# A change to a kernel

A Trainium2 kernel in Tile. Each change is traced through the code before it is run; then its result is given, and at the end why.

## The inputs

From the reference program:

~~~python
kernel_name = 'mk_recurrent_d2_jaxref_r8_9585d6'
~~~

The reference program's inputs, by name, type and shape:

~~~text
L0_attn_x: float32 [4, 512, 128]
L0_attn_Wq: float32 [128, 1024]
L0_attn_Wk: float32 [128, 1024]
L0_attn_Wv: float32 [128, 1024]
L0_attn_Wo: float32 [1024, 128]
L0_attn_betas: float32 [1, 16, 1, 64]
L0_attn_memory0: float32 [1, 16, 64, 64]
L0_attn_z0: float32 [1, 16, 1, 64]
L0_ffn_Wr: float32 [128, 8]
L0_ffn_Wg: float32 [8, 128, 64]
L0_ffn_Wu: float32 [8, 128, 64]
L0_ffn_Wd: float32 [8, 64, 128]
L0_ffn_Sg: float32 [128, 128]
L0_ffn_Su: float32 [128, 128]
L0_ffn_Sd: float32 [128, 128]
L0_ffn_expert_bias: float32 [8]
L1_attn_Wq: float32 [128, 128]
L1_attn_bq: float32 [128]
L1_attn_Wk: float32 [128, 128]
L1_attn_bk: float32 [128]
L1_attn_Wv: float32 [128, 128]
L1_attn_bv: float32 [128]
L1_attn_Wo: float32 [128, 128]
L1_attn_bo: float32 [128]
L1_attn_phase_modulators: float32 [16, 16]
L1_attn_interference_weights: float32 [16]
L1_ffn_wg1: float32 [128, 32]
L1_ffn_bg1: float32 [32]
L1_ffn_wg2: float32 [32, 8]
L1_ffn_w_in: float32 [8, 128, 256]
L1_ffn_w_out: float32 [8, 256, 128]
~~~

## The kernel

This version passes the check below. Parts that the changes do not touch are left out, as marked.

~~~python
import math
from contextlib import ExitStack
from types import SimpleNamespace
import numpy as np
import concourse.bass as bass
import concourse.tile as tile
from concourse import bass_isa, mybir
from concourse.masks import make_identity
from concourse._compat import with_exitstack
F32 = mybir.dt.float32
I32 = mybir.dt.int32
BF16 = mybir.dt.bfloat16
# ... lines 13 to 16 left out
PSUM = bass.MemoryType.PSUM
P = 128
B, S, D = 4, 512, 128
# ... lines 20 to 60 left out
class Kernel:
# ... lines 62 to 244 left out
        half, t = (pool.tile([P, n], F32, name=f"{w}{name}") for w in ("half", "newt"))
# ... lines 246 to 252 left out
        for _ in range(3):
# ... lines 254 to 256 left out
    def norm_scale(self, mv, rstd, tiles, root=True):
# ... lines 258 to 279 left out
        bufs = 4 if self.four else 3
# ... lines 281 to 291 left out
        for at in range(0, 96, 32):
# ... lines 293 to 380 left out
                at = pool.tile([P, 4, 2, NE], F32, name=name("at", b), tag="at", bufs=2)
# ... lines 382 to 470 left out
    def attn0(self, xnT, g0, stack, between):
# ... lines 472 to 618 left out
        def attend(n):
# ... lines 620 to 631 left out
            both = pool.tile([P, 2, 2, 4], F32, name=f"rd{n}", tag="rd")
            sums = both[:, 0]
            self.vec1(nc.vector.tensor_scalar_max(sums, heads(ps)[:, :, :, DK], SUM_MIN / 2))
            t = pool.tile([P, 4, 2, DK], F32, name=f"t2{n}", tag="t2")
            divided(ps, over(t), both[:, 1], sums)
            self.vec1(nc.vector.tensor_tensor(self.sums0, both, self.sums0, ALU.max))
# ... lines 638 to 729 left out
    def begin_ffn1(self, pool, psum, layer, rooms=False):
# ... lines 731 to 736 left out
        xnT, acc, xn, hid, out = {}, {}, {}, {}, {}
# ... lines 738 to 745 left out
            before = pool.tile([P, P], BF16, name="before")
# ... lines 747 to 831 left out
            at = pool.tile([P, 4, 2, NE], F32, name=name("at", b), tag="at", bufs=2)
# ... lines 833 to 853 left out
        def down(b, e):
            h, eo = out[b, e], narrow("eo", b, e)
            if e == 0:
                acc[b] = self.of_batch("g", layer, b)
# ... lines 858 to 863 left out
            for k in range(4):
                w = gw[:, b * 4 + k, e : e + 1]
                if e == 0:
                    self.vec1(v.tensor_scalar_mul(acc[b][:, k, :], eo[:, k, :], w))
                else:
                    self.vec1(v.scalar_tensor_tensor(
                        acc[b][:, k, :], eo[:, k, :], w, acc[b][:, k, :], ALU.mult, ALU.add
# ... lines 871 to 936 left out
        def fetch(b, at, n=1):
            if at == 0:
                acc[b] = self.of_batch("g", layer, b)
                got[b] = acc[b], (
# ... lines 941 to 949 left out
        def joined(b, part):
# ... lines 951 to 954 left out
            else:
                self.vec1(v.tensor_add(acc[b], *got[b]))
# ... lines 957 to 959 left out
        )}, xnT=xnT, acc=acc)
    def ffn1(self, first, between, begun=False):
        late = None
        steps = [(b, e) for b in range(B) for e in range(NE)]
        if begun:
# ... lines 965 to 967 left out
        for at, (b, e) in enumerate(steps):
            up, down = (first.up2, first.down2) if begun and b else (first.up, first.down)
            if not begun or 0 < at < len(steps) - 1:
# ... lines 971 to 979 left out
    def gate1(self, pool, acc, name):
        t = pool.tile([P, 4, D], F32, name=f"th{name}", tag="pr1", bufs=2)
        self.act1(t, acc, AF.Tanh, scale=0.5)
        self.pool1(self.nc.gpsimd.tensor_scalar(t, t, 0.5, 0.5, ALU.mult, ALU.add))
        self.pool1(self.nc.gpsimd.tensor_mul(acc, acc, t))
# ... lines 985 to 1002 left out
        of = {}
# ... lines 1004 to 1022 left out
        one, n3 = place[:, 0:1], SCALE1**3
# ... lines 1024 to 1038 left out
        of = self.heads1(pool, keep)
# ... lines 1040 to 1046 left out
        row = pool.tile([n, 1], F32, name="row")
# ... lines 1048 to 1085 left out
        ps = psum.tile([P, 2, WL * H1], F32, name="ownp", tag="t")
# ... lines 1087 to 1348 left out
        at = VALUES + (k * H1 + h) * STRIP - 9 * slot
# ... lines 1350 to 1356 left out
        src, row, full = now["table"], 4 * S, 8 * S
# ... lines 1358 to 1374 left out
        two = slice(2 * half, 2 * half + 2)
# ... lines 1376 to 1378 left out
        v, two = self.nc.vector, slice(2 * half, 2 * half + 2)
# ... lines 1380 to 1388 left out
    def bank1(self, b, mm):
        now, psum = self.now1[b], self.a1p
        def pe():
            out = [
                psum.tile([P, S], F32, name=f"b1_{b}_{mm}_{o}", tag="mix", bufs=2)
# ... lines 1394 to 1410 left out
    def sums1(self, b, mm):
        psum = self.a1p
        def pe():
            ps = psum.tile([P, S], F32, name=f"den{b}_{mm}", tag="mix", bufs=2)
# ... lines 1415 to 1423 left out
        def rest(ps):
            t = self.inv1[b, mm] = self.a1.tile([P, S], F32, name=f"inv{b}_{mm}", tag="inv", bufs=1)
            def inverse(half):
                self.vec1(self.nc.vector.reciprocal(t[:, half], ps[:, half]))
            if b == B - 1:
                return inverse(slice(0, S))
            inverse(slice(0, S // 2))
            return lambda: inverse(slice(S // 2, S))
        return pe, rest
    def quotients1(self, b, mm, x):
        psum = self.a1p
        def pe():
            out = []
            for o in range(2):
                ps = psum.tile([P, S], F32, name=f"mix{b}_{mm}_{x}_{o}", tag="mix", bufs=2)
                rows = slice(o * 64, o * 64 + 64)
                self.mm1(
                    ps, lhsT=self.to_mix[rows, x, mm].rearrange("p q r -> p (q r)"),
                    rhs=self.inv1[b, mm][rows], start=True, stop=True,
                )
                out.append(ps)
            return out
        def rest(out):
            for o in range(2):
                m = 2 * mm + o
                t = self.a1.tile([P, S], F32, name=f"pr{b}_{m}_{x}", tag=f"pr{x}", bufs=4 - 2 * x)
                self.vec1(self.nc.vector.tensor_mul(t, self.banks1[b, m, x], out[o]))
                if x == 0:
                    self.prod1[b, m] = t
                else:
                    self.pool1(
                        self.nc.gpsimd.tensor_add(self.prod1[b, m], self.prod1[b, m], t)
                    )
        return pe, rest
    def output1(self, b, g1):
        nc, psum = self.nc, self.a1p
        def pe():
            po = psum.tile([P, 4, D], F32, name=f"po1_{b}", tag="mix", bufs=2)
            for k in range(4):
                for m in range(4):
                    self.mm1(
                        po[:, k, :], lhsT=self.prod1[b, m][:, k * P : (k + 1) * P],
                        rhs=self.wo_rep[:, m], start=(m == 0), stop=(m == 3),
                    )
            return po
        def rest(po):
            y = self.a1.tile([P, 4, D], F32, name=f"y{b}", tag="pr1", bufs=2)
            self.vec1(nc.vector.tensor_tensor(y, po, bc(self.b1["o"], 1, 4), ALU.add))
            self.pool1(nc.gpsimd.tensor_mul(y, y, g1[b]))
            self.pool1(nc.gpsimd.tensor_add(y, y, self.x[:, b * 4 : b * 4 + 4, :]))
            for k in range(4):
                self.dma1(self.tiles_of(self.out, b * 4 + k), y[:, k])
        return pe, rest
    def large1(self, flag):
        nc, pool, bounds, nb = self.nc, self.a1, self.bounds, 2 * B * H1
        v = nc.vector
        every = pool.tile([P, nb + 2], F32, name="every", bufs=1)
        def first():
            self.vec1(v.tensor_reduce(bounds[:, nb : nb + 1], self.sums0[:, 0], AX.XY, ALU.max))
            self.vec1(v.tensor_reduce(
                bounds[:, nb + 1 : nb + 2], self.sums0[:, 1], AX.XY, ALU.max
            ))
            self.pool1(nc.gpsimd.partition_all_reduce(every, bounds, P, bass_isa.ReduceOp.max))
        def second():
            big = pool.tile([P, B * H1], F32, name="big", bufs=1)
            self.vec1(v.tensor_mul(big, every[:, 0 : B * H1], every[:, B * H1 : nb]))
            most = pool.tile([P, 1], F32, name="most")
            self.vec1(v.tensor_reduce(most, big, AX.X, ALU.max))
            large = pool.tile([P, 1], F32, name="large")
            self.vec1(v.tensor_reduce(large, every[:, 0 : B * H1], AX.X, ALU.max))
            bad = pool.tile([P, 4], F32, name="bad")
            for k, (value, limit) in enumerate((
                (most, (LIMIT / SCALE1) ** 2), (every[:, nb : nb + 1], SUM_MAX),
                (every[:, nb + 1 : nb + 2], 1.0 / SUM_MIN), (large, BIG),
            )):
                self.vec1(v.tensor_scalar(bad[:, k : k + 1], value, limit, None, ALU.is_gt))
            self.vec1(v.tensor_reduce(most, bad, AX.X, ALU.max))
            self.vec1(v.tensor_copy(flag, most))
        return first, second
    def end1(self, b, g1):
        nc, pool, psum = self.nc, self.a1, self.a1p
        v = nc.vector
        y = pool.tile([P, 4, D], F32, name="ye", tag="pr1", bufs=2)
        x = self.x[:, b * 4 : b * 4 + 4, :]
        self.pool1(nc.gpsimd.tensor_mul(y, g1[b], bc(self.b1["o"], 1, 4)))
        self.pool1(nc.gpsimd.tensor_add(y, y, x))
# ... lines 1510 to 1516 stand in the diff
            for k in range(4):
                self.mm1(
                    out[k // 2][:, k % 2, 0:D], lhsT=self.prod1[b, m][:, cols(k)],
                    rhs=self.wo_rep[:, m], start=(m == 0), stop=False,
                )
        def sums(j):
            for x in range(2):
                for half in range(2):
                    self.mm1(
                        den[half * 64 : half * 64 + 64, j],
                        lhsT=self.to_den[:, x, 3].rearrange("p q w -> p (q w)"),
                        rhs=self.banks1[b, 3, x][:, cols(2 * half + j)],
                        start=(x == 0), stop=(x == 1),
                    )
# ... lines 1531 to 1540 stand in the diff
                    rows = slice(half * 64, half * 64 + 64)
                    self.mm1(
# ... lines 1543 to 1548 stand in the diff
                        t[:, half, x], self.banks1[b, 3, x][:, cols(2 * half + j)], ps[half][:, x]
                    ))
        def output(k):
            po, t = out[k // 2][:, k % 2, 0:D], prods[k % 2][:, k // 2]
            for x in range(2):
                self.mm1(
                    po, lhsT=t[:, x], rhs=self.wo_rep[:, 3], start=False, stop=(x == 1),
                )
            r = pool.tile([P, D], F32, name=f"re{k}", tag="re", bufs=1)
            self.vec1(v.tensor_mul(r, po, g1[b][:, k]))
            self.vec1(v.tensor_add(y[:, k], r, y[:, k]))
            self.dma1(self.tiles_of(self.out, b * 4 + k), y[:, k])
# ... lines 1561 to 1567 stand in the diff
    def alone(self, b):
        self.alone1 = self.first1[0][:, 0].rearrange("p (m x r) -> p m x r", m=2, x=2)
        for half in range(2):
            for m in range(2):
                for x in range(2):
                    self.dma1(
                        self.alone1[half * 64 : half * 64 + 64, m, x],
                        self.to_mix[m * 64 : m * 64 + 64, x, 1].rearrange("p q r -> p (q r)"),
                    )
    def sums_alone(self, b):
        def pe():
            ps = self.a1p.tile([P, S], F32, name=f"dena{b}", tag="mix", bufs=2)
            for x in range(2):
                for half in range(2):
                    self.mm1(
                        ps[half * 64 : half * 64 + 64, 0 : S // 2],
                        lhsT=self.to_den[:, x, 2].rearrange("p q w -> p (q w)"),
                        rhs=self.banks1[b, 2, x][:, half * S // 2 : (half + 1) * S // 2],
                        start=(x == 0), stop=(x == 1),
                    )
            return ps
        def rest(ps):
            t = self.inv1[b, 2] = self.a1.tile([P, S], F32, name=f"inva{b}", tag="bank0", bufs=3)
            self.vec1(self.nc.vector.reciprocal(t[:, 0 : S // 2], ps[:, 0 : S // 2]))
        return pe, rest
    def quotients_alone(self, b):
        def pe():
            out = [
                self.a1p.tile([P, 2, S // 2], F32, name=f"mixa{b}_{half}", tag="mix", bufs=2)
                for half in range(2)
            ]
            for x in range(2):
                for half in range(2):
                    rows = slice(half * 64, half * 64 + 64)
                    self.mm1(
                        out[half][:, x], lhsT=self.alone1[rows, 0, x],
                        rhs=self.inv1[b, 2][rows, 0 : S // 2], start=True, stop=True,
                    )
            return out
        def rest(out):
            ts = [
                self.a1.tile([P, S], F32, name=f"pra{b}_{x}", tag=f"pr{x}", bufs=4 - 2 * x)
                for x in range(2)
            ]
            for half, ps in enumerate(out):
                at = slice(half * S // 2, (half + 1) * S // 2)
                for x in range(2):
                    self.vec1(self.nc.vector.tensor_mul(
                        ts[x][:, at], self.banks1[b, 2, x][:, at], ps[:, x]
                    ))
                self.pool1(self.nc.gpsimd.tensor_add(ts[0][:, at], ts[0][:, at], ts[1][:, at]))
            self.prod1[b, 2] = ts[0]
        return pe, rest
    def scores1(self, i, psum, tag, bufs):
        b, m, k = i // 16, i // 4 % 4, i % 4
        now = self.now1[b]
        out = [
            psum.tile([P, 2, S], F32, name=f"s{i}_{pair}", tag=tag, bufs=bufs)
            for pair in range(2)
        ]
        for r in range(4):
            rows = slice(r % 2 * HALF, r % 2 * HALF + HALF)
            self.mm1(
                out[r // 2][:, r % 2], lhsT=now["k", m][rows, r // 2, k * P : (k + 1) * P],
                rhs=now["q", m][rows, r // 2], start=True, stop=True,
            )
        return out
    def function1(self, i, f, src, place=None):
        out = []
        for pair in range(2):
            if place is not None:
                t = place[:, 2 * pair : 2 * pair + 2]
            else:
                t = self.a1.tile([P, 2, S], F32, name=f"e{f}_{i}_{pair}", tag=f"e{f}", bufs=4)
            if f == 0:
                self.act1(t, src[pair], AF.Exp, scale=SCALE1 * A)
            elif i and pair and i % 16 in RELIEVED[i // 16 == B - 1]:
                self.vec1(self.nc.vector.tensor_mul(t, src[pair], src[pair]))
            else:
                self.act1(t, src[pair], AF.Square)
# ... lines 1648 to 1655 left out
    def attn1(self, xnT, g1, rest):
# ... lines 1657 to 1660 left out
        ) as self.a1p:
# ... lines 1662 to 1666 left out
            def over_keys(i, f, ex):
                b, m, k = i // 16, i // 4 % 4, i % 4
                if k == 0 and f == 0:
                    accs[b, m] = psum.tile([P, S], F32, name=f"acc{b}_{m}", tag="acc", bufs=2)
# ... lines 1671 to 1718 left out
            for i in range(n):
# ... lines 1720 to 1738 left out
                chunks = [mixing(b, t)] + [
                    x for fb, at in ((b + 1, t), (b + 2, t - 16)) if fb < B
                    for x in self.prepared1(fb, xnT, psum, ("mix", 2)).get(at, [])
# ... lines 1742 to 1974 left out
    def head1(self, pool, psum, name, n, b, h, comb):
        nc = self.nc
        u, rows = h // 4, slice((h % 4) * 32, (h % 4) * 32 + D1)
        ps = psum.tile([P, S], F32, name=f"s{name}", tag="s")
# ... lines 1979 to 1982 left out
        acc = pool.tile([P, S], F32, name=f"acc{name}", tag="acc")
        for w0 in range(0, WL, WC):
# ... lines 1985 to 2005 left out
            for w in range(WC):
                if w0 + w == 0:
                    nc.vector.tensor_scalar_mul(acc, ex[:, w, :], den[:, w : w + 1])
                else:
                    nc.vector.scalar_tensor_tensor(
                        acc, ex[:, w, :], den[:, w : w + 1], acc, ALU.mult, ALU.add
                    )
        pt = psum.tile([P, 4, P], F32, name=f"pt{name}", tag="pt")
        for k in range(4):
            nc.tensor.transpose(pt[:, k, :], acc[:, k * P : (k + 1) * P], self.ident)
# ... lines 2016 to 2025 left out
    def run(self):
# ... lines 2027 to 2121 left out
        for b, at, then in ((2, 20, 33), (3, 28, 50)):
# ... lines 2123 to 2126 left out
        flag = self.attn1(first.xnT, first.acc, rest)
# ... lines 2128 to 2131 left out
    def run_any(self):
        tc = self.tc
        with tc.tile_pool(name="wf1c", bufs=1) as wf1:
# ... lines 2135 to 2142 left out
            ) as psum:
# ... lines 2144 to 2151 left out
                for b in range(B):
                    self.gate1(pool, first.acc[b], f"c{b}")
        with tc.tile_pool(name="keep", bufs=1) as keep:
# ... lines 2155 to 2158 left out
            self.attn1_any(first.acc)
# ... lines 2160 to 2183 left out
~~~

## The check

Each version is built for the chip and then run in the instruction-level simulator with its race detector on. The run must end, and the outputs must be finite and agree with the reference within bounds. A version can fail by a data race, a semaphore race, a deadlock, NaN or inf, wrong values, a read of memory that it has not written, or a refusal by the build. The simulator fills memory that was never written with NaN and refuses most reads of bytes that still belong to an earlier tile. Tile gives a tile its slot at its first write; tiles of one tag take their slots in the order in which the code first writes them, while other ready work may be reordered; a deadlock over slots is found when the kernel is built. The race detector takes semaphore waits and drains, with what follows from them, as order. Queue order serves between TensorE's matmuls and transposes, except in the row-tile case below; on another engine it does not order a compute instruction's write after an earlier compute instruction's read, whatever the distance. It also counts as data races, when nothing orders them, two engines on one PSUM bank and 32-partition quadrant, reads included; two matmuls from different row tiles of one tiling mode into one bank and quadrant; and two Pool instructions in which different Q7 cores both read or both write the same 16 partitions, the cores being counted from each operand's start partition. A wait on an engine's compute instruction covers its earlier compute instructions. Most reads of SBUF or PSUM bytes last written under another tensor's name are refused, padding included.

## Change 1, to the kernel above

~~~diff
--- before.py
+++ after.py
@@ -1510,7 +1510,7 @@
         den = psum.tile([P, 2, P], F32, name="dene", tag="acc", bufs=2)
         inv = pool.tile([P, 2, P], F32, name="inve", tag="inv", bufs=1)
         out = [psum.tile([P, 2, S], F32, name=f"oute{k}", tag="s", bufs=2) for k in range(2)]
-        prods = {}
+        prods, mixed = {}, {}
         def cols(k):
             return slice(k * P, (k + 1) * P)
         def begun(m):
@@ -1531,10 +1531,14 @@
         def inverse(j):
             self.vec1(v.reciprocal(inv[:, j], den[:, j]))
         def mix(j):
-            ps = [
-                psum.tile([P, 2, P], F32, name=f"mixe{j}_{half}", tag="mix", bufs=2)
-                for half in range(2)
-            ]
+            if j:
+                both = psum.tile([P, 2, 2, P], F32, name=f"mixe{j}", tag="acc", bufs=2)
+                ps = [both[:, half] for half in range(2)]
+            else:
+                ps = [
+                    psum.tile([P, 2, P], F32, name=f"mixe{j}_{half}", tag="mix", bufs=2)
+                    for half in range(2)
+                ]
             t = prods[j] = pool.tile([P, 2, 2, P], F32, name=f"pre{j}", tag="pr0", bufs=4)
             for x in range(2):
                 for half in range(2):
@@ -1543,6 +1547,9 @@
                         ps[half][:, x], lhsT=self.alone1[rows, 1, x], rhs=inv[rows, j],
                         start=True, stop=True,
                     )
+            mixed[j] = ps
+        def multiplied(j):
+            ps, t = mixed[j], prods[j]
             for half in range(2):
                 for x in range(2):
                     self.vec1(v.tensor_mul(
@@ -1561,7 +1568,7 @@
         alone, rest = self.quotients_alone(b)
         for f, k in (
             (begun, 0), (begun, 1), (sums, 0), (sums, 1), (inverse, 0), (lambda _: rest(alone()), 0),
-            (mix, 0), (inverse, 1), (begun, 2), (mix, 1),
+            (inverse, 1), (mix, 0), (multiplied, 0), (mix, 1), (begun, 2), (multiplied, 1),
             (output, 0), (output, 2), (output, 1), (output, 3),
         ):
             f(k)
~~~

### Trace

1. The diff, hunk by hunk.
- Hunk 1: adds the Python dict `mixed` beside `prods`. No memory.
- Hunk 2: in `mix(j)`, for j = 1 the two PSUM tiles `mixe1_0`, `mixe1_1` (tag "mix", bufs=2) become two views `both[:, 0]`, `both[:, 1]` of one tile `mixe1` of shape [P, 2, 2, P] F32, tag "acc", bufs=2. For j = 0 the allocation is as before.
- Hunk 3: `mix` ends after its matmuls and stores `ps` in `mixed[j]`; the four `tensor_mul` move to a new function `multiplied(j)`. Tile `pre{j}` (tag "pr0", bufs=4) is still declared in `mix` and is first written in `multiplied`.
- Hunk 4: the order becomes `inverse 1, mix 0, multiplied 0, mix 1, begun 2, multiplied 1`, in place of `mix 0, inverse 1, begun 2, mix 1`.

2. Size of the new tile. `both` holds 2 × 2 × 128 = 512 fp32 per partition, 2048 bytes, exactly one PSUM bank. Tag "acc" already holds `acc{b}_{m}` of [P, S] F32 = 512 × 4 = 2048 bytes and `dene` of 2 × 128 × 4 = 1024 bytes. The tag's slot stays at one bank, so PSUM does not grow. Each matmul output is 128 columns inside that bank, and F32 is a legal matmul output.

3. Byte layout of `both`, per partition: half 0, x 0 at 0–511; half 0, x 1 at 512–1023; half 1, x 0 at 1024–1535; half 1, x 1 at 1536–2047. All four pieces share the bank and cover all 128 partitions, quadrants 0 to 3.

4. The matmuls of `mix(1)`, run by hand. The lines are `rows = slice(half * 64, half * 64 + 64)` and `ps[half][:, x], lhsT=self.alone1[rows, 1, x], rhs=inv[rows, j]`, with `start=True, stop=True`.
- x 0, half 0: operands on partitions 0–63, output bytes 0–511.
- x 0, half 1: operands on partitions 64–127, output bytes 1024–1535.
- x 1, half 0: partitions 0–63, bytes 512–1023.
- x 1, half 1: partitions 64–127, bytes 1536–2047.
The contraction is 64 partitions, starting at 0 or 64. The Trainium skill, "TensorE: Matmul & The Clock Gate", says the row of the tile position follows the partition where `lhsT` and `rhs` start, and that matmuls in distinct row groups run concurrently. So half 0 and half 1 are two row tiles of one tiling mode: 64 rows, with an output of 128 partitions.

5. Does anything order the half 0 matmul against the half 1 matmul in the shared bank? They write disjoint bytes, and they read `alone1` and `inv` without writing them, so no data flows from one to the next. They are neighbours on the TensorE queue, and the check states that queue order does not serve across row tiles; it counts two matmuls from different row tiles of one tiling mode into one bank and quadrant as a data race. The Trainium skill, "PSUM — Partial Sum Buffer", states that different row tiles may not access one bank at the same time, that software must synchronise them, and that the collision was measured. Before the change each half had its own live tile of tag "mix", hence its own bank, which is the separation that `quotients1`, `scores1` (`out[r // 2][:, r % 2]` aside, whose `HALF` is not printed) and `quotients_alone` bear on; that separation is what hunk 2 removes for j = 1.

6. The aside on `scores1` needs resolving. There `out[r // 2]` is [P, 2, S] F32, 4096 bytes, two banks; `[:, r % 2]` selects the bank and `rows` depends on `r % 2`. Each row tile therefore lands in its own bank, consistent with the rule. In `mix(1)` the index `half` now moves only 1024 bytes inside one bank. The body of `self.mm1` is left out; the printed lines put no wait between the first and second matmul of `mix(1)`. The pair is a bank conflict by the check's definition.

7. Written-bits in the shared bank. Every matmul of `mix(1)` has `start=True, stop=True` and overwrites its own 128 columns. A later start clears bits, not data, and nothing accumulates onto `both`. The values would be unaffected by the bits; the four pieces together write all 2048 bytes before `multiplied(1)` reads them.

8. Slots of tag "acc", bufs=2. `dene` takes one slot at `sums(0)` and is last read at `inverse(1)`, which comes before `mix(1)`. `mixe1` needs one slot at its first matmul. The slot of `dene` is released once `inverse(1)` on VectorE completes, and `inverse(1)` depends on `sums(1)`, earlier in the order. The first matmul of `mix(1)` needs `inv[:, 1]` from that same instruction anyway. No cycle forms, whichever earlier `acc{b}_{m}` holds the other slot.

9. Slots of tag "mix", bufs=2. `alone()` takes both with `mixa{b}_0`, `mixa{b}_1`; `rest` reads them on VectorE and frees them. `mix(0)` then takes both, and `multiplied(0)` frees them. No later step of the tuple asks for the tag.

10. Slots of tag "pr0", bufs=4. Live are `prod1[b, 0]`, `prod1[b, 1]`, `pra{b}_0` and `pre0`; `pre1` is the fifth. `prod1[b, 0]` is last read by `begun(0)`, first in the tuple, so its slot is free by `multiplied(1)`. First writes keep the order `pre0`, `pre1`.

11. The moved `inverse(1)`. It reads `den[:, 1]`, written by `sums(1)` earlier, and writes `inv[:, 1]`. `mix(0)` reads `inv[rows, 0]`, other bytes; `mix(1)` reads `inv[rows, 1]` after its writer in program order. All TensorE writes of `den` precede both reciprocals in the tuple, as before.

12. The moved `begun(2)`. It reads `prod1[b, 2]`, set in `rest` of `quotients_alone`, still earlier. It accumulates into `oute0`, `oute1` of tag "s", banks apart from `both`, so the starts of `mix(1)` clear none of their bits. It still precedes every `output(k)`, and the accumulation order m = 0, 1, 2, then 3 is unchanged.

13. `multiplied(j)` reads `mixed[j]` and `prods[j]`, both set by `mix(j)` earlier in the tuple. `output(k)` reads `prods[k % 2][:, k // 2]`: k = 0, 2 use `pre0`, k = 1, 3 use `pre1`, each written before. Each `tensor_mul` has one PSUM input, which is legal on VectorE; the tile framework serialises these reads against TensorE's writes within the tensor's bank.

14. Weighing. Space, slots, written-bits and read-before-write all close. The one fault is in `mix(1)`: matmuls from row tiles at partitions 0 and 64 write the same bank and quadrants of `mixe1` with only queue order between them. This holds on every schedule, and the race detector should report it as a PSUM bank conflict. The forecast is a data race.

Verdict before the run: it fails with a data race (chance of passing: 6 in 100).

### Result

The version failed with a data race.

~~~text
PsumBankConflict: PSUM bank conflict (core 0): PE WRITE(mixe1_10011) and the earlier PE WRITE(mixe1_10011) both use PSUM bank 1, partitions 0-31, and nothing orders them: the earlier instruction is PE instruction #5793 and engine PE is only synchronized with PE instructions through #5788. PSUM collision: two Tensor Engine matmuls from different row tiles (stationary operands at SBUF partitions 0 and 64, tiling mode 64x128) write the same PSUM bank quadrant (partitions 0-127 and 0-127) without ordering. The PE array runs different row tiles of one tiling mode concurrently; on trn2 this is NRT error 1004 (PSUM_COLLISION) at 4 or more fp32 columns per matmul and silently wrong sums at 1-2 columns.
Prior Instruction I-10013 :  PE Matmult wait:S[DVE_49]>=1036 out=[dt.float32@mixe1_10011_set:[[512, 128], [1, 128]]] in=[dt.float32@inve_9965_set+128:[[256, 64], [1, 128]], dt.float32@first0_6054_set+256:[[2048, 64], [1, 128]]] start_tensor_calc=True stop_tensor_calc=True tile_size=(64, 128) tile_position=(0, 0) 
Current Instruction I-10014 :  PE Matmult out=[dt.float32@mixe1_10011_set+256:[[512, 128], [1, 128]]] in=[dt.float32@inve_9965_set+16512:[[256, 64], [1, 128]], dt.float32@first0_6054_set+131328:[[2048, 64], [1, 128]]] start_tensor_calc=True stop_tensor_calc=True tile_size=(64, 128) tile_position=(64, 0) 
~~~

## Trying a fix

Steps 5 and 6 found this fault. Prior I-10013 writes `mixe1` at offset 0 from row tile (0, 0), current I-10014 at +256 from (64, 0); both use bank 1, and PE is synchronized only through #5788, before #5793. Each half needs its own bank, which two "acc" tiles give.

~~~diff
--- before.py
+++ after.py
@@ -1532,12 +1532,9 @@
             self.vec1(v.reciprocal(inv[:, j], den[:, j]))
         def mix(j):
-            if j:
-                both = psum.tile([P, 2, 2, P], F32, name=f"mixe{j}", tag="acc", bufs=2)
-                ps = [both[:, half] for half in range(2)]
-            else:
-                ps = [
-                    psum.tile([P, 2, P], F32, name=f"mixe{j}_{half}", tag="mix", bufs=2)
-                    for half in range(2)
-                ]
+            tag = "acc" if j else "mix"
+            ps = [
+                psum.tile([P, 2, P], F32, name=f"mixe{j}_{half}", tag=tag, bufs=2)
+                for half in range(2)
+            ]
             t = prods[j] = pool.tile([P, 2, 2, P], F32, name=f"pre{j}", tag="pr0", bufs=4)
             for x in range(2):
~~~

`mixe1_0` and `mixe1_1` are live together, so they hold different banks, and each bank sees one row tile. Each takes 1024 bytes in a 2048-byte slot, so PSUM does not grow. The new risk is that both "acc" slots are needed: `inverse(1)` frees the one of `dene`, and the last `acc{b}_{m}` is likely read before `banks1[b, 3]` exists, hence before `sums`. The moved steps could still hide a second fault, but none is visible. Chance of passing: 90 in 100.

The patched version passed the check.

The run confirms that the two tiles of j = 1 find "acc" slots without a deadlock and that no second fault shows; the patched version was not run on a chip. The patch cures the fault by giving each half its own bank, and it makes neither half's matmul wait for the other's. The second tile may have to wait for the earlier holder of its "acc" slot. It gives up the single tile `both`; tag "acc" for j = 1 and the new order stay. The forecast's last `acc{b}_{m}` rested on left-out lines, as its "likely" says. No other printed place needs mending.

## Why change 1 failed

The deciding rule is in the message and in the Trainium skill, "PSUM — Partial Sum Buffer": different row tiles of one tiling mode may not write one bank and quadrant at the same time, and software must synchronise them. The same matmul lines stand in the passing kernel. There each half had its own tile, `mixe{j}_{half}`, and so its own bank.

A chip would likely be harmed too (not run). The message and that page give error 1004 at 4 or more fp32 columns per matmul, and these matmuls write 128.

The trace in hindsight. The forecast of the trace was right. Step 5 decided it, and steps 2 to 4 supplied the numbers.

Step 6 rested on the left-out body of `self.mm1`. The message settles that doubt, since the second matmul is printed with no wait. Its aside on `scores1` rested on the unprinted `HALF`.

Steps 8 to 10 counted slots whose earlier holders are partly left out. The failing version was built and run, so no slot deadlock arose there. The patched version asks for one more "acc" slot than step 8 counted, and it passed as well. The trace named no second fault, and none showed.

To carry over. When separate PSUM tiles are merged into views of one tile, check the start partition of `lhsT` and `rhs` for each matmul that writes it. Matmuls from different row tiles of one tiling mode that write the same quadrant need different banks, or a wait or an explicit drain between them, even when their columns are disjoint.
